# A change to a kernel

A Trainium2 kernel in Tile for eight cores. Each change is traced through the code before it is run; then its result is given, and at the end why.

## The inputs

From the reference program:

~~~python
kernel_name = 'mk_adaln_ffn_d2_seqx_r8_296993'
~~~

The reference program's inputs, by name, type and shape, before any split over the cores:

~~~text
x: bfloat16 [32, 32, 512]
cond_128: bfloat16 [32, 128]
fside_S_0: bfloat16 [32]
L0_cond_weight: bfloat16 [32, 8, 9]
L0_cond_c_weight: bfloat16 [32, 128]
L0_ffn_w_gate: bfloat16 [8, 170, 64]
L0_ffn_w_up: bfloat16 [8, 170, 64]
L0_ffn_w_down: bfloat16 [8, 64, 170]
L1_cond_W0: bfloat16 [128, 128]
L1_cond_b0: bfloat16 [128]
L1_cond_W1: bfloat16 [128, 128]
L1_cond_b1: bfloat16 [128]
L1_cond_W2: bfloat16 [128, 8]
L1_cond_b2: bfloat16 [8]
L1_cond_weight: bfloat16 [8, 32, 32, 1]
L1_cond_bias_k: bfloat16 [8, 32]
L1_ffn_gate_w: bfloat16 [32, 512]
L1_ffn_expert_w: bfloat16 [32, 512, 512]
L1_ffn_expert_b: bfloat16 [32, 512]
~~~

## The kernel

This version passes the check below.

~~~python
import numpy as np
import ml_dtypes
from concourse import bass, mybir
from concourse.kernels.custom_comms.operand import get_peer_info
from concourse.libnrt import PhysicalAddress
F32 = mybir.dt.float32
BF = mybir.dt.bfloat16
U32 = mybir.dt.uint32
I32 = mybir.dt.int32
AF = mybir.ActivationFunctionType
ALU = mybir.AluOpType
AX = mybir.AxisListType
ET = mybir.EngineType
GROUPS = [list(range(8))]
CAP = 32
NW = 8 * 170 * 64
def input_shard_spec():
    ax = ("core_a", "core_b", "hbm")
    pair = ("core_a", "core_b")
    return {
        "x": (ax, None, None),
        "cond_128": (ax, None),
        "L0_ffn_w_gate": (pair, "hbm", None),
        "L0_ffn_w_up": (pair, "hbm", None),
        "L0_ffn_w_down": (pair, None, "hbm"),
    }
def _signs():
    tr = [(1, 2, 3), (1, 4, 5), (1, 7, 6), (2, 4, 6), (2, 5, 7), (3, 4, 7), (3, 6, 5)]
    s = np.zeros((8, 8), np.float32)
    s[0, :] = 1.0
    for i in range(1, 8):
        s[i, i] = 1.0
        s[i, 0] = -1.0
    for a, b, c in tr:
        for p, q, r in ((a, b, c), (b, c, a), (c, a, b)):
            s[q, r] = 1.0
            s[p, r] = -1.0
    return s
S = _signs()
def _variants():
    out = []
    for a in range(4):
        pats, idx = [], []
        for k in range(8):
            p = (S[2 * a, k], S[2 * a + 1, k])
            if p not in pats:
                pats.append(p)
            idx.append(pats.index(p))
        out.append((pats, idx))
    return out
VAR = _variants()
_COLS = {}
def _pack(name, parts):
    at, cols = 0, []
    for n, v in parts.items():
        v = np.asarray(v, np.float32)
        _COLS[n] = (name, at, at + v.shape[1])
        at += v.shape[1]
        cols.append(v)
    return np.concatenate(cols, 1).astype(ml_dtypes.bfloat16)
def _consts():
    p = np.arange(128)
    sg = np.zeros((128, 16))
    for a in range(4):
        for v, (s0, s1) in enumerate(VAR[a][0]):
            sg[:64, a * 4 + v] = s0
            sg[64:, a * 4 + v] = s1
    second = {
        "sgn": sg,
        "pm": np.broadcast_to(np.array([-1.0, 1.0, -1.0, 1.0])[None, :], (128, 4)),
        "m32": p[:, None] // 32 == np.arange(4)[None, :],
        "dI": p[:, None] % 32 == np.arange(32)[None, :],
        "io0": np.broadcast_to(np.arange(0, 32)[None, :], (128, 32)),
        "io1": np.broadcast_to(np.arange(1, 33)[None, :], (128, 32)),
    }
    third = {"krep": np.arange(8)[:, None] == np.arange(256)[None, :] // 32}
    return _pack("c2", second), _pack("c3", third)
def _down_blocks(i, kap):
    j0 = i & 1
    want = [(j0, S[i, 2 * kap]), (1 - j0, S[i, 2 * kap + 1])]
    have = [(0, 1), (1, 1), (0, -1), (1, -1), (0, 1), (1, 1), (0, -1)]
    for f in range(7):
        for l in range(f + 1, 7):
            if have[f] == want[0] and have[l] == want[1]:
                return f, l + 1, l - f
    raise AssertionError
def kernel(tc, ins, outs):
    nc = tc.nc
    out = outs[0]
    V, A, G, T, SY = nc.vector, nc.scalar, nc.gpsimd, nc.tensor, nc.sync
    c2, c3 = _consts()
    t2 = nc.inline_tensor(c2, name="consts2")
    t3 = nc.inline_tensor(c3, name="consts3")
    tz = nc.inline_tensor(np.zeros((128, 3584), ml_dtypes.bfloat16), name="zeros")
    with tc.sbuf_pool(name="sb", bufs=1) as sb, tc.psum_pool(name="ps", bufs=8) as ps:
        def pt(shape=(128, 512), dt=F32):
            return ps.tile(list(shape), dt, name="pt", tag="pt")
        def ptb():
            return pt((128, 1024), BF)
        def st(shape, dt=BF, name=None):
            return sb.tile(list(shape), dt, name=name)
        C2 = st([128, c2.shape[1]], name="C2")
        C3 = st([8, c3.shape[1]], name="C3")
        tiles = {"c2": C2, "c3": C3}
        K = {n: tiles[w][:, a:b] for n, (w, a, b) in _COLS.items()}
        wgu = st([85, 2, 3, 64], name="wgu")
        wd = st([128, 85], name="wd")
        xp = st([128, 520], name="xp")
        wcv = st([8, 32, 9], name="wcv")
        cd = st([4, 128], name="cd")
        ccw = st([32, 128], name="ccw")
        fs = st([1, 32], name="fs")
        W0 = st([128, 128], name="W0")
        W1 = st([128, 128], name="W1")
        W2 = st([128, 8], name="W2")
        b0 = st([1, 128], name="b0")
        b1 = st([1, 128], name="b1")
        b2 = st([1, 8], name="b2")
        wc = st([128, 2, 32], name="wc")
        bk = st([8, 32], name="bk")
        gw = st([32, 512], name="gw")
        eb = st([32, 512], name="eb")
        SY.dma_start(out=wgu[:, 0, 0:2, :], in_=ins["L0_ffn_w_gate"].rearrange("j o d -> o j d"))
        A.dma_start(out=wgu[:, 1, 0:2, :], in_=ins["L0_ffn_w_up"].rearrange("j o d -> o j d"))
        SY.dma_start(out=wd[:], in_=ins["L0_ffn_w_down"].rearrange("j d h -> (j d) h"))
        A.dma_start(out=wcv[:], in_=ins["L0_cond_weight"].rearrange("o c t -> c o t"))
        SY.dma_start(out=cd[:], in_=ins["cond_128"][:, :])
        SY.dma_start(out=ccw[:], in_=ins["L0_cond_c_weight"][:, :])
        SY.dma_start(out=fs[:], in_=ins["fside_S_0"][:].unsqueeze(0))
        SY.dma_start(out=W0[:], in_=ins["L1_cond_W0"][:, :])
        SY.dma_start(out=b0[:], in_=ins["L1_cond_b0"][:].unsqueeze(0))
        SY.dma_start(out=xp[:, 4:516], in_=ins["x"].rearrange("n c l -> (n c) l"))
        SY.dma_start(out=W1[:], in_=ins["L1_cond_W1"][:, :])
        SY.dma_start(out=b1[:], in_=ins["L1_cond_b1"][:].unsqueeze(0))
        SY.dma_start(out=C2[:], in_=t2[:, :])
        SY.dma_start(out=W2[:], in_=ins["L1_cond_W2"][:, :])
        SY.dma_start(out=b2[:], in_=ins["L1_cond_b2"][:].unsqueeze(0))
        SY.dma_start(out=C3[:], in_=t3[:, :])
        SY.dma_start(out=bk[:], in_=ins["L1_cond_bias_k"][:, :])
        SY.dma_start(out=wc[:], in_=ins["L1_cond_weight"].rearrange("(h k) o i u -> (k o) h (i u)", h=2))
        SY.dma_start(out=gw[:], in_=ins["L1_ffn_gate_w"][:, :])
        SY.dma_start(out=eb[:], in_=ins["L1_ffn_expert_b"][:, :])
        D = st([128, 8, 448], name="D")
        SY.dma_start(out=D[85:128].rearrange("p r f -> p (r f)"), in_=tz[0:43, :])
        ew = [st([128, 4, 512], name=f"ew{e}") for e in range(4)]
        pid = SY.partition_id()
        onest = st([128, 128], name="onest")
        G.memset(onest[:], 1.0)
        masks = {}
        def mask(name, rows, src, pattern, op, base, mult):
            if name not in masks:
                masks[name] = st([rows, 128], name=name)
            G.affine_select(
                out=masks[name][:], in_=src, pattern=pattern, compare_op=op, fill=0.0, base=base, channel_multiplier=mult
            )
            K[name] = masks[name][:]
        mask("ident", 128, onest[:], [[1, 128]], ALU.is_equal, 0, -1)
        mask("rep8", 8, onest[0:8, :], [[0, 16], [1, 8]], ALU.is_equal, 0, -1)
        mask("m8", 128, onest[:], [[-8, 16], [0, 8]], ALU.is_ge, 0, 1)
        mask("m8", 128, K["m8"], [[8, 16], [0, 8]], ALU.is_ge, 7, -1)
        mask("tri", 128, onest[:], [[1, 128]], ALU.is_ge, 0, -1)
        with tc.manual_schedule(engines={ET.PE, ET.Activation, ET.DVE}):
            _body(tc, nc, ins, out, locals())
def _body(tc, nc, ins, out, env):
    V, A, G, T, SY = nc.vector, nc.scalar, nc.gpsimd, nc.tensor, nc.sync
    sb, st, pt, ptb, K = env["sb"], env["st"], env["pt"], env["ptb"], env["K"]
    ident, iot0, iot1 = K["ident"], K["io0"], K["io1"]
    wgu, wd, xp, wcv = env["wgu"], env["wd"], env["xp"], env["wcv"]
    cd, ccw, fs, W0, W1, W2 = (env[n] for n in ("cd", "ccw", "fs", "W0", "W1", "W2"))
    b0, b1, b2, wc, bk, gw, eb, ew = (env[n] for n in ("b0", "b1", "b2", "wc", "bk", "gw", "eb", "ew"))
    warm = st([128, 512], name="warm")
    V.memset(warm[:], 0.0)
    halves = st([128, 128], F32, name="halves")
    V.memset(halves[:], 0.5 / NW)
    acc = st([128, 3], F32, name="acc")
    V.memset(acc[:], 0.0)
    ones = env["onest"][:]
    hT, D = st([128, 8, 2, 128], name="hT"), env["D"]
    V.memset(hT[64:128].rearrange("p k q f -> p (k q f)").bitcast(F32), 0.0)
    V.memset(xp[:, 0:4], 0.0)
    V.memset(xp[:, 516:520], 0.0)
    dum = st([128, 2], F32, name="dum")
    A.activation(dum[:, 0:1], halves[:, 0:1], AF.Gelu)
    def busy(n):
        p = pt()
        for _ in range(n):
            T.matmul(p[:], lhsT=warm[:, 0:128], rhs=warm[:], start=True, stop=True)
    busy(8)
    for m in range(2):
        V.tensor_reduce(
            acc[0:85, m : m + 1], wgu[:, m, 0:2, :].rearrange("p j d -> p (j d)"), axis=AX.X, op=ALU.add, apply_absolute_value=True
        )
    V.tensor_reduce(acc[:, 2:3], wd[:], axis=AX.X, op=ALU.add, apply_absolute_value=True)
    accs = st([128, 8, 3], F32, name="accs")
    with tc.collective(replica_groups=GROUPS, shared_outs=[accs[:]], sems=1) as cc:
        inc = cc.remote_dma_broadcast_einops(accs[:], acc[:], remote_sem=cc.sems[0], repeat="R p f -> S p R f")
        cc.wait_inc(cc.sems[0], inc, acquire=[accs[:]])
    A.copy(wgu[:, :, 2, :], wgu[:, :, 0, :])
    p = ptb()
    pv = p[:, 0 : 4 * 86].rearrange("p (g c) -> p g c", c=86)
    for m in range(2):
        for par in range(2):
            T.transpose(
                pv[:, m * 2 + par, 0:85], wgu[:, m, par : par + 2, :].rearrange("p j d -> p (j d)"), ident[0:85, 0:85]
            )
    ur = st([128, 2, 170], name="ur")
    A.copy(ur[:].rearrange("p m (g c) -> p (m g) c", c=85), pv[:, :, 0:85])
    wt = st([128, 9, 128], name="wt")
    wr = st([128, 8, 128], name="wr")
    wv = wcv[:].rearrange("c o t -> c t o")
    def conv_w(t0, n):
        p = pt()
        T.matmul(
            p[:, 0 : n * 128],
            lhsT=K["rep8"][0:8, :],
            rhs=wv[:, t0 : t0 + n, :].unsqueeze(2).to_broadcast([8, n, 4, 32]),
            start=True,
            stop=True,
        )
        return p[:, 0 : n * 128]
    def blocks(eng, t0, n, src):
        eng.tensor_tensor(
            wt[:, t0 : t0 + n, :],
            src,
            K["m8"].unsqueeze(1).to_broadcast([128, n, 128]),
            ALU.mult,
        )
    p = ptb()
    T.transpose(p[:, 0:4], cd[:], ident[0:4, 0:4])
    T.transpose(p[:, 4:36], ccw[:], ident[0:32, 0:32])
    cT = st([128, 36], name="cT")
    A.copy(cT[:], p[:, 0:36])
    cr = st([128, 4, 32], name="cr")
    G.tensor_tensor(
        cr[:],
        cT[:, 0:4].unsqueeze(2).to_broadcast([128, 4, 32]),
        cT[:, 4:36].unsqueeze(1).to_broadcast([128, 4, 32]),
        ALU.mult,
    )
    G.tensor_tensor(cr[0:1], cr[0:1], fs[:].unsqueeze(1).to_broadcast([1, 4, 32]), ALU.add)
    blocks(V, 8, 1, conv_w(8, 1).unsqueeze(1))
    p = pt()
    T.matmul(p[:, 0:24], lhsT=halves[:], rhs=accs[:].rearrange("p r f -> p (r f)"), start=True, stop=True)
    s2 = st([128, 3], F32, name="s2")
    ns2 = st([128, 3], F32, name="ns2")
    sums = p[:, 0:24].rearrange("p (r f) -> p f r", f=3)
    V.tensor_reduce(s2[:], sums, axis=AX.X, op=ALU.add)
    V.tensor_reduce(ns2[:], sums, axis=AX.X, op=ALU.add, negate=True)
    A.copy(wr[:, 0:4, :].rearrange("p t f -> p (t f)"), conv_w(0, 4))
    A.copy(wr[:, 4:8, :].rearrange("p t f -> p (t f)"), conv_w(4, 4))
    hi = st([128, 2, 170], name="hi")
    us = [st([128, 170], name=f"us{m}") for m in range(2)]
    U = st([128, 8, 340], name="U")
    for m in range(2):
        V.tensor_scalar(hi[:, m], ur[:, m], s2[:, m : m + 1], None, ALU.is_gt)
    for m in range(2):
        V.scalar_tensor_tensor(us[m][:], ur[:, m], ns2[:, m : m + 1], hi[:, m], ALU.is_lt, ALU.subtract)
    blocks(V, 0, 4, wr[:, 0:4, :])
    blocks(V, 4, 4, wr[:, 4:8, :])
    with tc.collective(replica_groups=GROUPS, shared_outs=[U[:]], sems=2) as cc:
        incs = [
            cc.remote_dma_broadcast_einops(
                U[:, :, m * 170 : m * 170 + 170], us[m][:], remote_sem=cc.sems[m], repeat="R p f -> S p R f"
            )
            for m in range(2)
        ]
        for m in range(2):
            cc.wait_inc(cc.sems[m], incs[m], acquire=[U[:, :, m * 170 : m * 170 + 170]])
    p = ptb()
    T.transpose(p[0:85, 0:128], wd[:], ident)
    dr = st([85, 128], name="dr")
    A.copy(dr[:], p[0:85, 0:128])
    xs = st([128, 4, 4, 128], name="xs")
    crf = cr[:].rearrange("p n c -> p (n c)")
    pcv = [None] * 4
    def variants(a, v0):
        nv = min(len(VAR[a][0]) - v0, 2)
        V.tensor_tensor(
            xs[:, a, v0 : v0 + nv, :],
            pcv[a][:, 0:128].unsqueeze(1).to_broadcast([128, nv, 128]),
            K["sgn"][:, a * 4 + v0 : a * 4 + v0 + nv].unsqueeze(2).to_broadcast([128, nv, 128]),
            ALU.mult,
        )
    def conv(a):
        p = pcv[a] = pt()
        for t in range(9):
            T.matmul(p[:, 0:128], lhsT=xp[:, a * 128 + t : a * 128 + t + 128], rhs=wt[:, t, :], start=(t == 0), stop=False)
        T.matmul(p[:, 0:128], lhsT=ones, rhs=crf, start=False, stop=True)
        variants(a, 0)
    p = pt()
    T.matmul(p[:, 0:4], lhsT=W0[:], rhs=cT[:, 0:4], start=True, stop=False)
    T.matmul(p[:, 0:4], lhsT=b0[:], rhs=ones[0:1, 0:4], start=False, stop=True)
    h1 = st([128, 4], name="h1")
    A.activation(h1[:], p[:, 0:4], AF.Gelu)
    busy(2)
    p = pt()
    T.matmul(p[:, 0:4], lhsT=W1[:], rhs=h1[:], start=True, stop=False)
    T.matmul(p[:, 0:4], lhsT=b1[:], rhs=ones[0:1, 0:4], start=False, stop=True)
    h2 = st([128, 4], name="h2")
    A.activation(h2[:], p[:, 0:4], AF.Gelu)
    conv(0)
    conv(1)
    p = pt()
    T.matmul(p[0:4, 0:8], lhsT=h2[:], rhs=W2[:], start=True, stop=False)
    T.matmul(p[0:4, 0:8], lhsT=ones[0:1, 0:4], rhs=b2[:], start=False, stop=True)
    sm = st([4, 8], F32, name="sm")
    sv = st([4, 4], F32, name="sv")
    V.tensor_reduce(sv[:, 0:1], p[0:4, 0:8], axis=AX.X, op=ALU.max, negate=True)
    conv(2)
    conv(3)
    A.activation(sm[:], p[0:4, 0:8], AF.Exp, bias=sv[:, 0:1], accum_out=sv[:, 1:2])
    A.activation(dum[:, 1:2], halves[:, 0:1], AF.Silu)
    nsg = st([128, 1], F32, name="nsg")
    fin = st([128, 1], F32, name="fin")
    V.tensor_scalar(nsg[:], s2[:, 0:1], -2.0, None, ALU.mult)
    for a in range(1, 4):
        variants(a, 2)
    hd = st([85, 128], name="hd")
    td = st([85, 128], name="td")
    ds = st([85, 512], name="ds")
    V.tensor_scalar(hd[:], dr[:], s2[0:85, 2:3], None, ALU.is_gt)
    V.scalar_tensor_tensor(td[:], dr[:], ns2[0:85, 2:3], hd[:], ALU.is_lt, ALU.subtract)
    G.tensor_tensor(
        ds[:].rearrange("p (v f) -> p v f", v=4),
        td[:].unsqueeze(1).to_broadcast([85, 4, 128]),
        K["pm"][0:85, :].unsqueeze(2).to_broadcast([85, 4, 128]),
        ALU.mult,
    )
    V.scalar_tensor_tensor(fin[:], s2[:, 1:2], -4.0, s2[:, 2:3], ALU.mult, ALU.mult)
    with tc.collective(replica_groups=GROUPS, shared_outs=[D[0:85]], sems=1) as cc:
        inc = cc.remote_dma_broadcast_einops(D[0:85], ds[:, 0:448], remote_sem=cc.sems[0], repeat="R p f -> S p R f")
        cc.wait_inc(cc.sems[0], inc, acquire=[D[0:85]])
    SY, pid = nc.sync, env["pid"]
    for e in range(4):
        G.tensor_copy(ew[e][0:1, 0, 0:1], D[0:1, 0, 0:1])
        SY.dma_start(
            out=ew[e][:],
            in_=ins["L1_ffn_expert_w"][bass.ds(pid * 4 + e, 1), :, :].rearrange("e (c p) d -> p (e c) d", p=128),
        )
    V.reciprocal(sv[:, 2:3], sv[:, 1:2])
    att = st([4, 8], name="att")
    V.tensor_scalar(att[:], sm[:], sv[:, 2:3], None, ALU.mult)
    h = st([128, 8, 2, 85], name="h")
    U5 = U[:].rearrange("p (b h) (m q o) -> p b h q m o", h=2, m=2, q=2)
    def gate_up(k):
        p = pt()
        for a in range(4):
            m = (2 * a) ^ k
            T.matmul(
                p[:, 0:340],
                lhsT=xs[:, a, VAR[a][1][k], :],
                rhs=U5[:, m // 2, :, m % 2],
                start=(a == 0),
                stop=(a == 3),
            )
        p4 = p[:, 0:340].rearrange("p (h m o) -> p h m o", h=2, m=2)
        sl = sb.tile([128, 2, 85], F32, name="sl", tag="sl", bufs=3)
        A.activation(sl[:], p4[:, :, 0, :], AF.Silu, scale=nsg[:, 0:1])
        V.tensor_tensor(h[:, k], p4[:, :, 1, :], sl[:], ALU.mult)
    def h_t(k):
        p = ptb()
        for q in range(2):
            T.transpose(p[0:85, q * 128 : (q + 1) * 128], h[:, k, q, :], ident)
        dst = hT[0:85, k, :, :].rearrange("p q f -> p (q f)")
        if k % 2 == 0:
            A.copy(dst, p[0:85, 0:256])
        else:
            V.tensor_copy(dst, p[0:85, 0:256])
    gate_up(0)
    gate_up(1)
    p = ptb()
    T.transpose(p[0:8, 0:4], att[:], ident[0:4, 0:4])
    attT = st([8, 4], name="attT")
    V.tensor_copy(attT[:], p[0:8, 0:4])
    gate_up(2)
    h_t(0)
    R = st([8, 4, 32], name="R")
    V.tensor_tensor(
        R[:],
        attT[:].unsqueeze(2).to_broadcast([8, 4, 32]),
        bk[:].unsqueeze(1).to_broadcast([8, 4, 32]),
        ALU.mult,
    )
    Rm = R[:].rearrange("p n o -> p (n o)")
    p = pt()
    for hf in range(2):
        T.matmul(p[:, hf * 4 : hf * 4 + 4], lhsT=K["krep"][:, hf * 128 : hf * 128 + 128], rhs=attT[:], start=True, stop=True)
    gate_up(3)
    E = st([128, 8, 32], name="E")
    V.tensor_tensor(
        E[:],
        p[:, 0:8].unsqueeze(2).to_broadcast([128, 8, 32]),
        K["dI"].unsqueeze(1).to_broadcast([128, 8, 32]),
        ALU.mult,
    )
    h_t(1)
    gate_up(4)
    h_t(2)
    pagg = pt()
    for hf in range(2):
        T.matmul(
            pagg[:, 0:32],
            lhsT=E[:, hf * 4 : hf * 4 + 4, :].rearrange("p n o -> p (n o)"),
            rhs=wc[:, hf, :],
            start=(hf == 0),
            stop=(hf == 1),
        )
    gate_up(5)
    BT = st([128, 4, 32], name="BT")
    V.tensor_tensor(
        BT[:],
        pagg[:, 0:32].unsqueeze(1).to_broadcast([128, 4, 32]),
        K["m32"].unsqueeze(2).to_broadcast([128, 4, 32]),
        ALU.mult,
    )
    h_t(3)
    gate_up(6)
    h_t(4)
    gT = st([128, 4, 32], name="gT")
    p = ptb()
    for c in range(4):
        T.transpose(p[:, c * 32 : c * 32 + 32], gw[:, c * 128 : (c + 1) * 128], ident[0:32, 0:32])
    T.transpose(p[:, 128:256], BT[:].rearrange("p n i -> p (n i)"), ident)
    pab = pt()
    T.matmul(pab[:, 0:1], lhsT=Rm, rhs=ones[0:8, 0:1], start=True, stop=True)
    gate_up(7)
    B = st([128, 128], name="B")
    V.tensor_copy(gT[:].rearrange("p c e -> p (c e)"), p[:, 0:128])
    V.tensor_copy(B[:], p[:, 128:256])
    Bm = B[:]
    ab = st([128, 1], F32, name="ab")
    V.tensor_copy(ab[:], pab[:, 0:1])
    h_t(5)
    every = [st([128, 7, 256], name=f"every{i}") for i in range(2)]
    for i in range(2):
        A.dma_start(out=every[i][:].rearrange("p r f -> p (r f)"), in_=env["tz"][:, 0:1792])
    D4 = D[:].rearrange("p (b h) (v f) -> p b h v f", h=2, v=7)
    accd = [pt() for _ in range(4)]
    def down(kap, i):
        f, l, stp = _down_blocks(i, kap)
        for q in range(2):
            T.matmul(
                accd[kap][:, 0:128],
                lhsT=hT[:, i, q, :],
                rhs=D4[:, (i >> 1) ^ kap, q, f:l:stp, :],
                start=(i == 0 and q == 0),
                stop=(i == 7 and q == 1),
            )
    for i in range(4):
        down(0, i)
    h_t(6)
    for i in range(4):
        down(1, i)
    for i in range(4, 6):
        down(0, i)
    h_t(7)
    for i in range(4, 6):
        down(1, i)
    down(0, 6)
    down(1, 6)
    down(0, 7)
    down(1, 7)
    x1 = st([128, 512], F32, name="x1")
    y1 = st([128, 512], F32, name="y1")
    x1b = st([128, 512], name="x1b")
    x2T = st([128, 4, 128], name="x2T")
    x2 = st([128, 512], name="x2")
    pms = [pt() for _ in range(3)]
    p2 = pt()
    for b, n in enumerate((256, 128, 128)):
        T.matmul(pms[b][:, 0:n], lhsT=ones[0:8, :], rhs=Rm.unsqueeze(1).to_broadcast([8, n // 128, 128]), start=True, stop=True)
    def resid(c):
        cs = slice(c * 128, c * 128 + 128)
        V.scalar_tensor_tensor(x1b[:, cs], accd[c][:, 0:128], fin[:, 0:1], xp[:, 4 + c * 128 : 132 + c * 128], ALU.mult, ALU.add)
    def mix(c):
        cs = slice(c * 128, c * 128 + 128)
        b, o = (0, c * 128) if c < 2 else (c - 1, 0)
        T.matmul(pms[b][:, o : o + 128], lhsT=x1b[:, cs], rhs=Bm, start=False, stop=True, skip_group_check=True)
        if c == 1:
            A.copy(x2T[:, 0:2].rearrange("p c f -> p (c f)"), pms[0][:, 0:256])
        elif c > 1:
            A.copy(x2T[:, c], pms[b][:, 0:128])
    def rest(c):
        cs = slice(c * 128, c * 128 + 128)
        A.activation(y1[:, cs], accd[c][:, 0:128], AF.Copy, scale=fin[:, 0:1])
        G.tensor_tensor(x1[:, cs], y1[:, cs], xp[:, 4 + c * 128 : 132 + c * 128], ALU.add)
    resid(0)
    resid(1)
    for i in range(8):
        down(2, i)
    mix(0)
    mix(1)
    rest(0)
    rest(1)
    resid(2)
    for i in range(8):
        down(3, i)
    mix(2)
    resid(3)
    rest(2)
    WT = [st([128, 4, 512], name=f"WT{e}") for e in range(4)]
    def expert_t(e, c2, p=None, cs=(0, 1)):
        p = ptb() if p is None else p
        for c in cs:
            for oc in range(4):
                T.transpose(
                    p[:, c * 512 + oc * 128 : c * 512 + oc * 128 + 128],
                    ew[e][:, oc, (c2 * 2 + c) * 128 : (c2 * 2 + c + 1) * 128],
                    ident,
                )
        return e, c2, p
    def expert_c(held, eng):
        e, c2, p = held
        dst = WT[e][:, c2 * 2 : c2 * 2 + 2, :].rearrange("p c f -> p (c f)")
        if eng is A:
            A.copy(dst, p[:])
        else:
            eng.tensor_copy(dst, p[:])
    T.matmul(p2[:, 0:384], lhsT=Bm, rhs=x1b[:, 0:384], start=True, stop=True)
    p0 = ptb()
    expert_t(0, 0, p0, (0,))
    mix(3)
    pl = pt()
    for c in range(4):
        if c == 3:
            held = expert_t(0, 0, p0, (1,))
        T.matmul(pl[:, 0:32], lhsT=x2T[:, c, :], rhs=gT[:, c, :], start=(c == 0), stop=(c == 3))
    T.matmul(p2[:, 384:512], lhsT=Bm, rhs=x1b[:, 384:512], start=True, stop=True, skip_group_check=True)
    expert_c(held, A)
    A.activation(x2[:], p2[:], AF.Identity, bias=ab[:, 0:1])
    expert_c(expert_t(0, 1), A)
    rest(3)
    mx = st([128, 8], F32, name="mx")
    mi = st([128, 8], U32, name="mi")
    V.max(mx[:], pl[:, 0:32])
    V.max_index(mi[:], mx[:], pl[:, 0:32])
    oe = st([128, 2, 32], name="oe")
    V.tensor_tensor(
        oe[:],
        iot0.unsqueeze(1).to_broadcast([128, 2, 32]),
        mi[:, 0:2].unsqueeze(2).to_broadcast([128, 2, 32]),
        ALU.is_equal,
    )
    p0 = ptb()
    expert_t(1, 0, p0, (0,))
    pp = pt()
    T.matmul(pp[:, 0:32], lhsT=K["tri"], rhs=oe[:, 0, :], start=True, stop=False)
    T.matmul(pp[:, 0:32], lhsT=K["tri"], rhs=oe[:, 1, :], start=False, stop=True)
    held = [expert_t(1, 0, p0, (1,)), expert_t(1, 1)]
    p0 = ptb()
    expert_t(2, 0, p0, (0,))
    msk = st([128, 32], name="msk")
    V.tensor_tensor(msk[:], oe[:, 0, :], oe[:, 1, :], ALU.add)
    pos = st([128, 32], name="pos")
    V.tensor_tensor(pos[:], pp[:, 0:32], msk[:], ALU.mult)
    P = st([128, 2, 8, 2, CAP], name="P")
    posv = pos[:].rearrange("p (s h e) -> p h s e", h=2, e=2)
    def slots(eng, hf):
        eng.tensor_tensor(
            P[:, hf],
            iot1.unsqueeze(1).unsqueeze(1).to_broadcast([128, 8, 2, CAP]),
            posv[:, hf].unsqueeze(3).to_broadcast([128, 8, 2, CAP]),
            ALU.is_equal,
        )
    kmx = st([128, 8], F32, name="kmx")
    slots(V, 0)
    G.tensor_tensor(
        P[:, 1],
        iot1.unsqueeze(1).unsqueeze(1).to_broadcast([128, 8, 2, CAP]),
        posv[:, 1].unsqueeze(3).to_broadcast([128, 8, 2, CAP]),
        ALU.subtract,
    )
    V.max(kmx[:], pp[:, 0:32])
    expert_c(held[0], V)
    XS = [st([128, 8, 4, 64], name=f"XS{i}") for i in range(2)]
    XG = [st([128, 8, 256], name=f"XG{i}") for i in range(2)]
    pg = [pt() for _ in range(4)]
    def gather_part(hf, c, q, s0, s1, eng):
        T.matmul(
            q,
            lhsT=x2[:, c * 128 : (c + 1) * 128],
            rhs=P[:, hf, s0:s1].rearrange("p s e q -> p (s e q)"),
            start=True,
            stop=True,
        )
        src = q.rearrange("p (s f) -> p s f", f=64)
        if eng is V:
            V.tensor_copy(XS[hf][:, s0:s1, c, :], src)
        else:
            A.copy(XS[hf][:, s0:s1, c, :], src)
    def gather(hf, c, eng):
        gather_part(hf, c, pg[c][:], 0, 8, eng)
    def send(hf):
        with tc.collective(replica_groups=GROUPS, shared_outs=[XG[hf][:]], sems=1) as cc:
            inc = cc.remote_dma_broadcast_einops(
                XG[hf][:], XS[hf][:].rearrange("p s c f -> p s (c f)"), remote_sem=cc.sems[0], rearrange="R P S F -> S P R F"
            )
            cc.wait_inc(cc.sems[0], inc, acquire=[XG[hf][:]])
    gather(0, 0, A)
    gather(0, 1, V)
    gather(0, 2, A)
    gather_part(0, 3, pg[3][:, 0:256], 0, 4, A)
    gather_part(0, 3, pp[:, 256:512], 4, 8, V)
    send(0)
    V.tensor_scalar(P[:, 1], P[:, 1], 0.0, None, ALU.is_equal)
    expert_c(held[1], V)
    expert_c(expert_t(2, 0, p0, (1,)), A)
    expert_c(expert_t(2, 1), V)
    spare = pt(), ptb()
    over = int(np.float32(CAP + 1).view(np.int32))
    flag = nc.values_load(kmx[127:128, 0:1].bitcast(I32), engines={ET.PE, ET.Activation, ET.DVE, ET.SP})
    with tc.If(flag >= over):
        _overflow(tc, nc, ins, env, spare, x1, x2T, oe, mx, msk, pos)
    gather(1, 0, A)
    gather(1, 1, V)
    gather(1, 2, A)
    gather(1, 3, A)
    send(1)
    held = [expert_t(3, 0), expert_t(3, 1)]
    XR = st([128, 2, 4, 4, 8, 16], name="XR")
    def relay(hf, c):
        V.tensor_copy(XR[:, hf, c], XG[hf][:, :, c * 64 : c * 64 + 64].rearrange("p r (g s) -> p g r s", s=16))
    def ffn(pf, hf, g, c, c0, n):
        T.matmul(
            pf[:, 0:n],
            lhsT=XR[:, hf, c, g].rearrange("p r s -> p (r s)"),
            rhs=WT[hf * 2 + g // 2][:, c, c0 : c0 + n],
            start=(c == 0),
            stop=(c == 3),
        )
    YA = st([128, 4, 512], name="YA")
    parts = ((0, 256), (256, 128), (384, 128))
    YB = [st([128, 4, n], name=f"YB{i}") for i, (_, n) in enumerate(parts)]
    Z = st([128, 8, 512], name="Z")
    PT = st([128, 8, 128], name="PT")
    cwT = st([32, 128], name="cwT")
    pa = [pt() for _ in range(4)]
    for c in range(4):
        relay(0, c)
        for g in range(4):
            ffn(pa[g], 0, g, c, 0, 512)
    cwt = _weights(nc, st, oe, mx, "")
    Pw = st([128, 8, 2, 2, CAP], name="Pw")
    cwv = cwt[:].rearrange("p (s h e) -> p h s e", h=2, e=2)
    for hf in range(2):
        G.tensor_tensor(Pw[:, :, hf], P[:, hf], cwv[:, hf].unsqueeze(3).to_broadcast([128, 8, 2, CAP]), ALU.mult)
    expert_c(held[0], A)
    expert_c(held[1], V)
    for c in range(4):
        relay(1, c)
    for g in range(4):
        if g % 2 == 1:
            A.copy(YA[:, g, :], pa[g][:])
        else:
            V.tensor_copy(YA[:, g, :], pa[g][:])
    for i, (c0, n) in enumerate(parts):
        if i == 2:
            p = ptb()
            for c in range(8):
                T.transpose(p[:, c * 128 : (c + 1) * 128], Pw[:, c].rearrange("p h e q -> p (h e q)"), ident)
            A.copy(PT[:, 0:4].rearrange("p c f -> p (c f)"), p[:, 0:512])
            V.tensor_copy(PT[:, 4:8].rearrange("p c f -> p (c f)"), p[:, 512:1024])
            p = ptb()
            T.transpose(p[0:32, 0:128], cwt[:], ident)
            V.tensor_copy(cwT[:], p[0:32, 0:128])
        for g in range(4):
            p = pt()
            for c in range(4):
                ffn(p, 1, g, c, c0, n)
            if g % 2 == 0:
                A.copy(YB[i][:, g, :], p[:, 0:n])
            else:
                V.tensor_copy(YB[i][:, g, :], p[:, 0:n])
    ret = "R (S s) g f -> S (g s) R f"
    zs = [Z[0:64]] + [Z[64:128, :, c0 : c0 + n] for c0, n in parts]
    with tc.collective(replica_groups=GROUPS, shared_outs=[Z[:]], sems=4) as cc:
        incs = [
            cc.remote_dma_broadcast_einops(z, y[:], remote_sem=cc.sems[i], rearrange=ret)
            for i, (z, y) in enumerate(zip(zs, [YA] + YB))
        ]
        for i, z in enumerate(zs):
            cc.wait_inc(cc.sems[i], incs[i], acquire=[z])
    pc = [pt() for _ in parts]
    res = [st([128, 256], name=f"res{i}") for i in range(2)]
    for q, (c0, n) in zip(pc[:2], parts):
        T.matmul(q[:, 0:n], lhsT=cwT[:], rhs=eb[:, c0 : c0 + n], start=True, stop=False)
    for i, (c0, n) in enumerate(parts):
        o = c0 % 256
        q = pc[i][:, 0:n]
        if i == 2:
            T.matmul(q, lhsT=cwT[:], rhs=eb[:, c0 : c0 + n], start=True, stop=False)
        for c in range(8):
            T.matmul(q, lhsT=PT[:, c, :], rhs=Z[:, c, c0 : c0 + n], start=False, stop=(c == 7))
        V.tensor_tensor(res[c0 // 256][:, o : o + n], q, x1[:, c0 : c0 + n], ALU.add)
    with tc.collective(
        replica_groups=GROUPS, shared_outs=[every[0][:], every[1][:]], sems=2, alternate_barrier_sems=True
    ) as cc:
        for arm in tc.SwitchCoreId([ET.Pool], n=512):
            chip = _chip(arm)
            if arm.logical % 8:
                peer = get_peer_info(arm.pa, chip[0])
                for i in range(2):
                    cc.remote_dma(
                        every[i][:, arm.logical % 8 - 1, :],
                        res[i][:],
                        remote_sem=cc.sems[i],
                        pid=peer.peer_pid,
                        routing_id=peer.peer_routing_id,
                        dma_engine_mask=peer.peer_dma_mask,
                    )
            else:
                total = sum(get_peer_info(pa, chip[0]).peer_dma_mask.bit_count() for pa in chip[1:])
                cc.wait_entry_barrier(synchronizes=[every[0][:], every[1][:]])
                for i in range(2):
                    cc.wait_inc(cc.sems[i], total, acquire=[every[i][:]])
    ov = out.rearrange("(r n) c l -> (n c) r l", r=8)
    for i in range(2):
        hs = slice(i * 256, i * 256 + 256)
        A.dma_start(out=ov[:, 0, hs], in_=res[i][:])
        SY.dma_start(out=ov[:, 1:8, hs], in_=every[i][:])
def _chip(arm):
    mine = [PhysicalAddress(arm.pa.node_id, arm.pa.rid, pnc) for pnc in range(8)]
    mine.sort(key=lambda pa: pa.to_logical())
    assert [pa.to_logical() for pa in mine] == [arm.logical - arm.logical % 8 + r for r in range(8)]
    return mine
def _weights(nc, st, oe, mx, name):
    V, A = nc.vector, nc.scalar
    df = st([128, 4], F32, name="df" + name)
    cwt = st([128, 32], name="cwt" + name)
    tw = st([128, 32], name="tw" + name)
    V.tensor_tensor(df[:, 0:1], mx[:, 0:1], mx[:, 1:2], ALU.subtract)
    A.activation(df[:, 1:2], df[:, 0:1], AF.Tanh, scale=0.5)
    V.tensor_scalar(df[:, 2:3], df[:, 1:2], 0.5, 0.5, ALU.mult, ALU.add)
    V.tensor_scalar(df[:, 3:4], df[:, 1:2], -0.5, 0.5, ALU.mult, ALU.add)
    V.tensor_scalar(tw[:], oe[:, 0, :], df[:, 2:3], None, ALU.mult)
    V.scalar_tensor_tensor(cwt[:], oe[:, 1, :], df[:, 3:4], tw[:], ALU.mult, ALU.add)
    return cwt
def _overflow(tc, nc, ins, env, spare, x1, x2T, oe, mx, msk, pos):
    V, A, T, SY = nc.vector, nc.scalar, nc.tensor, nc.sync
    sb, st, pt, ptb, K = env["sb"], env["st"], env["pt"], env["ptb"], env["K"]
    pf, pb = spare
    T.matmul(pf[:, 0:32], lhsT=env["onest"][:], rhs=msk[:], start=True, stop=True)
    key = st([128, 32], F32, name="key")
    V.scalar_tensor_tensor(key[:], pf[:, 0:32], 32.0, K["io0"], ALU.mult, ALU.add)
    kmx = st([128, 8], F32, name="kmxo")
    kix = st([128, 8], U32, name="kix")
    V.max(kmx[:], key[:])
    V.max_index(kix[:], kmx[:], key[:])
    cwt = _weights(nc, st, oe, mx, "o")
    left = st([128, 32], F32, name="left")
    V.scalar_tensor_tensor(left[:], pos[:], float(CAP) + 0.5, cwt[:], ALU.is_gt, ALU.mult)
    kif = st([128, 8], F32, name="kif")
    V.tensor_copy(kif[:], kix[:])
    sel = st([128, 32], F32, name="sel")
    wj = st([128, 1], F32, name="wj")
    we = st([128, 4, 512], name="we")
    weT = st([128, 4, 512], name="weT")
    key_over = int(np.float32(32 * (CAP + 1)).view(np.int32))
    def expert(j):
        e = nc.values_load(kix[0:1, j : j + 1], engines={ET.SP}, min_val=0, max_val=31)
        SY.dma_start(
            out=we[:], in_=ins["L1_ffn_expert_w"][bass.ds(e, 1), :, :].rearrange("e (c p) d -> p (e c) d", p=128)
        )
        V.tensor_scalar(sel[:], K["io0"], kif[:, j : j + 1], None, ALU.is_equal)
        V.tensor_tensor(sel[:], sel[:], left[:], ALU.mult)
        V.tensor_reduce(wj[:], sel[:], axis=AX.X, op=ALU.add)
        for c2 in range(2):
            for c in range(2):
                for oc in range(4):
                    o = c * 512 + oc * 128
                    T.transpose(pb[:, o : o + 128], we[:, oc, (c2 * 2 + c) * 128 : (c2 * 2 + c + 1) * 128], K["ident"])
            A.copy(weT[:, c2 * 2 : c2 * 2 + 2, :].rearrange("p c f -> p (c f)"), pb[:])
        for c in range(4):
            T.matmul(pf[:], lhsT=x2T[:, c, :], rhs=weT[:, c, :], start=(c == 0), stop=(c == 3))
        V.scalar_tensor_tensor(x1[:], pf[:], wj[:, 0:1], x1[:], ALU.mult, ALU.add)
    def chain(j):
        expert(j)
        if j + 1 < 256 // (CAP + 1):
            more = nc.values_load(kmx[0:1, j + 1 : j + 2].bitcast(I32), engines={ET.PE, ET.Activation, ET.DVE, ET.SP})
            with tc.If(more >= key_over):
                chain(j + 1)
    chain(0)
~~~

## The check

Each version is built for the chip and then run in the instruction-level simulator with its race detector on. The run must end, and the outputs must be finite and agree with the reference within bounds. A version can fail by a data race, a semaphore race, a deadlock, NaN or inf, wrong values, a read of memory that it has not written, or a refusal by the build. The simulator fills memory that was never written with NaN and refuses most reads of bytes that still belong to an earlier tile. Tile gives a tile its slot at its first write; tiles of one tag take their slots in the order in which the code first writes them, while other ready work may be reordered; a deadlock over slots is found when the kernel is built.

## Change 1, to the kernel above

~~~diff
--- before.py
+++ after.py
@@ -225,6 +225,8 @@
             K["m8"].unsqueeze(1).to_broadcast([128, n, 128]),
             ALU.mult,
         )
+    psum = pt()
+    T.matmul(psum[:, 0:24], lhsT=halves[:], rhs=accs[:].rearrange("p r f -> p (r f)"), start=True, stop=True)
     p = ptb()
     T.transpose(p[:, 0:4], cd[:], ident[0:4, 0:4])
     T.transpose(p[:, 4:36], ccw[:], ident[0:32, 0:32])
@@ -238,16 +240,14 @@
         ALU.mult,
     )
     G.tensor_tensor(cr[0:1], cr[0:1], fs[:].unsqueeze(1).to_broadcast([1, 4, 32]), ALU.add)
-    blocks(V, 8, 1, conv_w(8, 1).unsqueeze(1))
-    p = pt()
-    T.matmul(p[:, 0:24], lhsT=halves[:], rhs=accs[:].rearrange("p r f -> p (r f)"), start=True, stop=True)
+    w8 = conv_w(8, 1)
     s2 = st([128, 3], F32, name="s2")
     ns2 = st([128, 3], F32, name="ns2")
-    sums = p[:, 0:24].rearrange("p (r f) -> p f r", f=3)
+    sums = psum[:, 0:24].rearrange("p (r f) -> p f r", f=3)
     V.tensor_reduce(s2[:], sums, axis=AX.X, op=ALU.add)
     V.tensor_reduce(ns2[:], sums, axis=AX.X, op=ALU.add, negate=True)
     A.copy(wr[:, 0:4, :].rearrange("p t f -> p (t f)"), conv_w(0, 4))
-    A.copy(wr[:, 4:8, :].rearrange("p t f -> p (t f)"), conv_w(4, 4))
+    w4 = conv_w(4, 4)
     hi = st([128, 2, 170], name="hi")
     us = [st([128, 170], name=f"us{m}") for m in range(2)]
     U = st([128, 8, 340], name="U")
@@ -255,8 +255,6 @@
         V.tensor_scalar(hi[:, m], ur[:, m], s2[:, m : m + 1], None, ALU.is_gt)
     for m in range(2):
         V.scalar_tensor_tensor(us[m][:], ur[:, m], ns2[:, m : m + 1], hi[:, m], ALU.is_lt, ALU.subtract)
-    blocks(V, 0, 4, wr[:, 0:4, :])
-    blocks(V, 4, 4, wr[:, 4:8, :])
     with tc.collective(replica_groups=GROUPS, shared_outs=[U[:]], sems=2) as cc:
         incs = [
             cc.remote_dma_broadcast_einops(
@@ -266,10 +264,8 @@
         ]
         for m in range(2):
             cc.wait_inc(cc.sems[m], incs[m], acquire=[U[:, :, m * 170 : m * 170 + 170]])
-    p = ptb()
-    T.transpose(p[0:85, 0:128], wd[:], ident)
-    dr = st([85, 128], name="dr")
-    A.copy(dr[:], p[0:85, 0:128])
+    pdr = ptb()
+    T.transpose(pdr[0:85, 0:128], wd[:], ident)
     xs = st([128, 4, 4, 128], name="xs")
     crf = cr[:].rearrange("p n c -> p (n c)")
     pcv = [None] * 4
@@ -292,24 +288,31 @@
     T.matmul(p[:, 0:4], lhsT=b0[:], rhs=ones[0:1, 0:4], start=False, stop=True)
     h1 = st([128, 4], name="h1")
     A.activation(h1[:], p[:, 0:4], AF.Gelu)
-    busy(2)
+    A.copy(wr[:, 4:8, :].rearrange("p t f -> p (t f)"), w4)
+    blocks(V, 0, 4, wr[:, 0:4, :])
+    blocks(V, 4, 4, wr[:, 4:8, :])
+    blocks(V, 8, 1, w8.unsqueeze(1))
+    busy(1)
     p = pt()
     T.matmul(p[:, 0:4], lhsT=W1[:], rhs=h1[:], start=True, stop=False)
     T.matmul(p[:, 0:4], lhsT=b1[:], rhs=ones[0:1, 0:4], start=False, stop=True)
     h2 = st([128, 4], name="h2")
     A.activation(h2[:], p[:, 0:4], AF.Gelu)
-    conv(0)
-    conv(1)
+    A.activation(dum[:, 1:2], halves[:, 0:1], AF.Silu)
+    dr = st([85, 128], name="dr")
+    A.copy(dr[:], pdr[0:85, 0:128])
+    for a in range(4):
+        conv(a)
     p = pt()
     T.matmul(p[0:4, 0:8], lhsT=h2[:], rhs=W2[:], start=True, stop=False)
     T.matmul(p[0:4, 0:8], lhsT=ones[0:1, 0:4], rhs=b2[:], start=False, stop=True)
+    sv = st([4, 4], F32, name="sv")
+    zt = st([4, 8], F32, name="zt")
+    rz = st([4, 8], F32, name="rz")
     sm = st([4, 8], F32, name="sm")
-    sv = st([4, 4], F32, name="sv")
     V.tensor_reduce(sv[:, 0:1], p[0:4, 0:8], axis=AX.X, op=ALU.max, negate=True)
-    conv(2)
-    conv(3)
-    A.activation(sm[:], p[0:4, 0:8], AF.Exp, bias=sv[:, 0:1], accum_out=sv[:, 1:2])
-    A.activation(dum[:, 1:2], halves[:, 0:1], AF.Silu)
+    V.tensor_scalar(zt[:], p[0:4, 0:8], sv[:, 0:1], None, ALU.add)
+    A.activation(zt[:], zt[:], AF.Tanh, scale=0.5)
     nsg = st([128, 1], F32, name="nsg")
     fin = st([128, 1], F32, name="fin")
     V.tensor_scalar(nsg[:], s2[:, 0:1], -2.0, None, ALU.mult)
@@ -337,6 +340,10 @@
             out=ew[e][:],
             in_=ins["L1_ffn_expert_w"][bass.ds(pid * 4 + e, 1), :, :].rearrange("e (c p) d -> p (e c) d", p=128),
         )
+    V.tensor_scalar(rz[:], zt[:], -1.0, 1.0, ALU.mult, ALU.add)
+    V.reciprocal(rz[:], rz[:])
+    V.scalar_tensor_tensor(sm[:], zt[:], 1.0, rz[:], ALU.add, ALU.mult)
+    V.tensor_reduce(sv[:, 1:2], sm[:], axis=AX.X, op=ALU.add)
     V.reciprocal(sv[:, 2:3], sv[:, 1:2])
     att = st([4, 8], name="att")
     V.tensor_scalar(att[:], sm[:], sv[:, 2:3], None, ALU.mult)
~~~

### Trace

1. Hunks in order.
 - Hunk 1: new `psum = pt()` and its fp32 matmul over `accs`, ahead of the `cd`/`ccw` transposes.
 - Hunk 2: the tap-8 product goes into a held tile `w8`. The old sum matmul goes, `sums` reads `psum`, and `conv_w(4, 4)` is held as `w4`.
 - Hunk 3: two `blocks(V, ...)` calls leave this place.
 - Hunk 4: the `wd` transpose goes to a held `pdr`, and its copy `dr` moves later.
 - Hunk 5: after the first Gelu come the `wr[:, 4:8]` copy, three `blocks` and `busy(1)`. Silu, the `dr` copy and all four `conv` follow the second Gelu. Exp becomes a subtraction and a Tanh, with new tiles `zt` and `rz`.
 - Hunk 6: `rz`, `sm` and the sum `sv[:, 1:2]` are computed on VectorE before the existing reciprocal.
 - Tag `pt` (8 slots, one bank each) is touched throughout. No semaphore count changes.

2. Names. `sums = psum[:, 0:24]...` reads the tile that the new matmul writes. `w8` is the `p[:, 0:128]` returned by `conv_w(8, 1)`, so `w8.unsqueeze(1)` is [128,1,128], matching `wt[:, 8:9, :]`. `w4` is [128,512], matching the flattened `wr[:, 4:8, :]`. `p = pcv[a] = pt()` is local to `conv`, so the outer `p` read by `sv[:, 0:1]` and `zt` is the W2 tile. `dr` is copied from `pdr[0:85, 0:128]` before `hd` and `td` read it in program order.

3. Does every tap of `wt` exist before `conv(0)`? Writers on VectorE are taps 0–3, 4–7, then 8, all emitted before the `conv` loop. Their sources are `wr[:, 0:4]` (ACT copy in hunk 2), `wr[:, 4:8]` (ACT copy just before the blocks) and `w8`. Nine matmuls read `wt[:, t, :]` for t = 0..8, so all nine are covered, and Tile adds the waits.

4. PSUM slots, in first-write order: 1 `busy(8)`; 2 `wgu` transposes; 3 `psum`; 4 `cd`/`ccw` transposes; 5 `w8`; 6 `conv_w(0,4)`; 7 `w4`; 8 `pdr`. The eight slots are full here. Does tile 9 (W0) find a free one? Tile 1 has no reader, and its matmuls precede on the same queue, so its slot is free. Tile 10, `busy(1)`, can take tile 2's slot, released by the ACT copy into `ur`. Tile 11 (W1) can take tile 3's, released by the `ns2` reduction.

5. Next, tiles 12–15 are `conv(0..3)` and 16 is W2. By then tile 4 is released by the `cT` copy, 6 by the `wr` copy, 7 by the second `wr` copy, 5 by `blocks(V, 8, ...)`, and 8 by the `dr` copy, each emitted before the conv loop. Tiles 9 and 10 are free after the first Gelu and the busy matmul. At the W2 write, at most four conv tiles are live beside it. `pcv[0]` ends after its only `variants(0, 0)`, while 1–3 end after `variants(a, 2)`, ahead of the `gate_up` vector work. Eight slots suffice.

6. Is there a cycle between the fixed engine orders?
 - TensorE: psum, cd/ccw, w8, conv_w(0), w4, wd, W0, busy, W1, convs, W2.
 - ACT: ur, cT, wr 0:4, Gelu h1, wr 4:8, Gelu h2, Silu, dr, Tanh.
 - VectorE: s2/ns2, hi, us, blocks 0, 4, 8, variants, max, zt, nsg, variants, hd/td, fin, rz onward.
 W1 needs h1, which needs W0 only. Blocks 4 needs the copy after Gelu h1, whose sources precede it. The convs need the blocks, which need nothing from the convs. Tanh needs `zt`, which needs W2; `rz` follows Tanh, and nothing earlier on ACT waits for `rz`. Every edge points forward in the text.

7. The psum matmul now blocks TensorE on the first exchange before the `cd` transposes. Can that stall the exchange itself? `acc` comes from VectorE reductions of `wgu` and `wd`, and its broadcast needs no TensorE output. The GpSimd `cr` product now depends through `cT` on `accs` having arrived, so it cannot precede that wait. The second exchange needs `us`, which needs s2, `ur` and ns2, none of which depend on `cr`. All cores run this text, so no peer waits for a later step.

8. Exchanges. `accs`, `U` and `D` keep their `sems`, `incs` and `acquire` regions. `us` is complete before its broadcast by data dependence, and removing `blocks` there removes no producer of `us`. `ds` still comes from `td` on GpSimd. No increment is added or dropped.

9. Values of the new softmax. `sv[:, 0:1]` is the negated maximum, so `zt` = z ≤ 0. With t = tanh(z/2), `rz` = 1 − t, which lies in [1, 2], so its reciprocal is finite. `scalar_tensor_tensor(sm, zt, 1.0, rz, add, mult)` gives (1+t)/(1−t) = e^z. The sum over eight columns replaces `accum_out`; the maximum's term is about 1, so the second reciprocal is safe. Cancellation in 1+t for very negative z costs only tiny absolute error. The Trainium skill's ScalarE page gives tanh a tighter generation budget (4 ULP) than exp (400).

10. Operand rules. `zt` takes one PSUM tensor plus a [4,1] fp32 SBUF scalar. The Trainium skill's PSUM page limits VectorE to one PSUM tensor input and does not count pointer scalars. The other new operations are fp32 in SBUF from partition 0, so two-input operations start in one quadrant. The in-place Tanh and reciprocal use identical input and output patterns. `sv[:, 3:4]` is unwritten but unread. The new tiles add 32 bytes per partition each.

11. Could reading `w8` from PSUM beside later TensorE writes collide? `w8` holds its own whole bank until `blocks(V, 8, ...)` releases it, and so do `w4` and `pdr`. The two `psum` reductions precede the slot's reuse through the release, so the bank is not shared.

12. No fault was found. The riskiest new access is the longer hold on `w8`, `w4` and `pdr` with all eight slots taken. It closes because `busy(8)` and the `ur` copy leave slots for W0 and `busy(1)`, and the `blocks` and `dr` copy lines come before `conv(0)`. The forecast is that the version should end with finite, agreeing outputs.

Verdict before the run: it passes the check (chance of passing: 90 in 100).

### Result

The version passed the check.

## Why change 1 passed

A near version read memory that it had not written, or went out of bounds:

~~~text
concourse.bass_interp.WorkerFailure: Worker process crashed during simulation: 1 (exit code 1), 2 (exit code 1), 3 (exit code 1), 4 (exit code 1), 5 (exit code 1), 6 (exit code 1), 7 (exit code 1), 8 (exit code 1)
Worker 1 raised RuntimeError: Attempt to read data for sbuf tensor wr_199 (id: 43) accessed memory that's uninitialized
(The other workers' errors are in this exception's `raised`, and on stderr.)
~~~

From that version to this one:

~~~diff
--- before.py
+++ after.py
@@ -256,7 +256,4 @@
     for m in range(2):
         V.scalar_tensor_tensor(us[m][:], ur[:, m], ns2[:, m : m + 1], hi[:, m], ALU.is_lt, ALU.subtract)
-    blocks(V, 0, 4, wr[:, 0:4, :])
-    blocks(V, 4, 4, wr[:, 4:8, :])
-    blocks(V, 8, 1, w8.unsqueeze(1))
     with tc.collective(replica_groups=GROUPS, shared_outs=[U[:]], sems=2) as cc:
         incs = [
@@ -293,4 +290,7 @@
     A.activation(h1[:], p[:, 0:4], AF.Gelu)
     A.copy(wr[:, 4:8, :].rearrange("p t f -> p (t f)"), w4)
+    blocks(V, 0, 4, wr[:, 0:4, :])
+    blocks(V, 4, 4, wr[:, 4:8, :])
+    blocks(V, 8, 1, w8.unsqueeze(1))
     busy(1)
     p = pt()
~~~

The easiest place to break is `wr[:, 4:8, :]`. The change turns its immediate copy into a held PSUM tile, `w4 = conv_w(4, 4)`, and writes `wr` only after the first Gelu, by `A.copy(wr[:, 4:8, :].rearrange("p t f -> p (t f)"), w4)`. The only reader of those bytes is `blocks(V, 4, 4, wr[:, 4:8, :])`, and in this version it stands after that copy. Tile therefore records a true read-after-write and makes VectorE wait for ACT.

The near version has the copy in the same late place but the three `blocks` calls before the `U` collective. The read then precedes the only write in the code, so there is no earlier write to wait for. Its message names `wr_199` and "uninitialized"; the reader is the taps 4–7 call, since only the taps 0–3 and taps 4–7 calls read `wr` and `wr[:, 0:4, :]` is copied before either place.

The deciding rule comes from the code's order and the message: dependencies follow the order in which accesses are written, and, for a VectorE read like this one, memory that was never written may not be read. Moving `blocks` below the copy closes it, and all three calls still precede `conv(0)`, which reads every tap of `wt`. Chip behaviour of this version: not run.

The trace in hindsight. The forecast was right. Step 3 decided it: it lists the writers of `wt` and their sources, and places the `wr[:, 4:8]` "ACT copy just before the blocks", which is the order the near version lacks. Step 12 ranked the hold on `w8`, `w4` and `pdr` as riskiest instead, though the near run failed on the copy order. The result settles the slot doubt of steps 4 and 5 and the ordering doubt of steps 6 and 7 for the build and the simulator, and step 9's rewritten softmax agreed with the reference within the bounds.

To carry over. When a copy into an SBUF tile is moved later while its PSUM source is held, check that each reader of the copied slice is also written after the copy, because Tile can only wait for a write that stands before the read.
